# A change to a kernel

A Trainium2 kernel in raw Bass. Each change is traced through the code before it is run; then its result is given, and at the end why.

## The inputs

The reference program's inputs, by name, type and shape:

~~~text
x: float32 [32, 64, 256]
ctx_1024: float32 [32, 64, 128]
pos_1xS: int32 [1, 64]
mask_BxS2_bk0: bool [32, 64]
mask_BxS_ik0: int32 [32, 64]
L0_xattn_ln_q_g: float32 [256]
L0_xattn_ln_q_b: float32 [256]
L0_xattn_Wq: float32 [256, 1024]
L0_xattn_Wkv: float32 [128, 2048]
L0_xattn_Wo: float32 [1024, 256]
L0_xattn_attn_gate: float32 [1]
L0_xattn_ln_ff_g: float32 [256]
L0_xattn_ln_ff_b: float32 [256]
L0_xattn_W1: float32 [256, 1024]
L0_xattn_W2: float32 [1024, 256]
L0_xattn_ff_gate: float32 [1]
L1_xattn_W_mem: float32 [256, 128]
L1_xattn_W_gate: float32 [256, 512]
L1_xattn_b_gate: float32 [256]
L1_xattn_norm_w: float32 [256]
L2_xattn_ln_in_w: float32 [256]
L2_xattn_ln_post_attn_w: float32 [256]
L2_xattn_ln_post_cross_w: float32 [256]
L2_xattn_v_qkv: float32 [256, 768]
L2_xattn_l_qkv: float32 [256, 768]
L2_xattn_v_dense: float32 [256, 256]
L2_xattn_l_dense: float32 [256, 256]
L2_xattn_cq_w: float32 [256, 128]
L2_xattn_ckv_w: float32 [128, 256]
L2_xattn_cdense_w: float32 [128, 256]
L2_xattn_v_gate: float32 [256, 688]
L2_xattn_v_up: float32 [256, 688]
L2_xattn_v_down: float32 [688, 256]
L2_xattn_l_gate: float32 [256, 688]
L2_xattn_l_up: float32 [256, 688]
L2_xattn_l_down: float32 [688, 256]
L3_xattn_ln_q_g: float32 [256]
L3_xattn_ln_q_b: float32 [256]
L3_xattn_Wq: float32 [256, 1024]
L3_xattn_Wkv: float32 [128, 2048]
L3_xattn_Wo: float32 [1024, 256]
L3_xattn_attn_gate: float32 [1]
L3_xattn_ln_ff_g: float32 [256]
L3_xattn_ln_ff_b: float32 [256]
L3_xattn_W1: float32 [256, 1024]
L3_xattn_W2: float32 [1024, 256]
L3_xattn_ff_gate: float32 [1]
~~~

## The kernel

This version passes the check below. Parts that the changes do not touch are left out, as marked.

~~~python
from contextlib import ExitStack
import numpy as np
import concourse.bass as bass
from concourse import mybir
ALU = mybir.AluOpType
ACT = mybir.ActivationFunctionType
AX = mybir.AxisListType
F32 = mybir.dt.float32
F32R = mybir.dt.float32r
BF16 = mybir.dt.bfloat16
I32 = mybir.dt.int32
U8 = mybir.dt.uint8
P = 128
BATCH = 32
SEQ = 64
TOK = BATCH * SEQ
D = 256
DC = D // P
CTX = 128
TILES = TOK // P
SORTED = TILES + 1
BT = 2
BLK = BT * P
NB = TOK // BLK
BB = BLK // SEQ
HEADS = 16
PAIRS = HEADS // 2
# ... lines 28 to 56 left out
    def __init__(self, core, name, banks, jobs):
        self.banks = banks
        self.full = [core.sem(f"{name}_full{b}") for b in banks]
        self.empty = [core.sem(f"{name}_empty{b}") for b in banks]
        self.at, fills, drains = {}, [0] * len(banks), [0] * len(banks)
        for n, (job, d) in enumerate(jobs):
            b = n % len(banks)
            self.at[job] = (b, fills[b], drains[b], d)
            fills[b] += 1
            drains[b] += d
        self.fills, self.drains = fills, drains
    def bank(self, job):
        return self.banks[self.at[job][0]]
    def full_of(self, job):
        return self.full[self.at[job][0]]
    def empty_of(self, job):
        return self.empty[self.at[job][0]]
    def filled(self, job, t):
        b, fills, _, _ = self.at[job]
        return t * self.fills[b] + fills + 1
# ... lines 77 to 79 left out
    def drained(self, job, t):
        b, _, drains, d = self.at[job]
        return t * self.drains[b] + drains + d
# ... lines 83 to 89 left out
def f32(part):
    return part.bitcast(F32)
# ... lines 92 to 94 left out
class Core:
    def __init__(self, nc, ctx, dram, out):
        self.nc, self.ctx, self.dram, self.out = nc, ctx, dram, out
        def sb(name, shape, dt=F32):
            return ctx.enter_context(nc.sbuf_tensor(name, shape, dt))
# ... lines 100 to 111 left out
        self.vm = sb("vm", [P, TILES + BT])
        self.not_vm = sb("not_vm", [P, TILES + BT])
        self.rope = sb("rope", [P, 32])
        self.rank = sb("rank", [P, TILES], I32)
        self.pick = sb("pick", [P, SORTED], I32)
# ... lines 117 to 130 left out
        self.low = -(-nc.sbuf_base // 64) * 64
        self.high = nc.sbuf_top // 64 * 64
        self.psum = ctx.enter_context(nc.psum_tensor("psum", [P, 8, 512], F32))
# ... lines 134 to 145 left out
    def sem(self, name):
        self.phase_sems.append(self.nc.alloc_semaphore(name=name))
        return self.phase_sems[-1]
# ... lines 149 to 162 left out
        at = [self.low_end[n]]
        def place(name, shape, dt=F32):
            size = int(np.prod(shape[1:])) * (2 if dt == BF16 else 4)
            size = -(-size // 64) * 64
            t = self.nc.alloc_sbuf_tensor_at(f"p{n}_{name}", shape, dt, offset=at[0])
            at[0] += size
            assert at[0] <= self.high_start[n], (n, name, at[0], self.high_start[n])
            return t
# ... lines 171 to 175 left out
class NextWeights:
    def __init__(self, core, n):
        self.core, self.n = core, n
        if n < len(WEIGHTS):
            self.landed = core.sem(f"w{n}_landed")
            self.high_done = core.sem(f"w{n}_high_done")
            self.low_done = core.sem(f"w{n}_low_done")
# ... lines 183 to 189 left out
    def split(self, pool, t, ready):
        if self.n >= len(WEIGHTS):
            return
        c = CHUNK[self.n]
        h, l = self.core.weights[self.n]
        at = bass.ds(t * c, c)
        raw = self.core.w_raw[:, 0:c]
        pool.wait_ge(self.landed, 16 * t + 16)
        pool.wait_ge(ready, 1)
        pool.tensor_copy(h[:, at], raw).then_inc(self.high_done, 1)
        pool.wait_ge(self.high_done, t + 1)
        pool.tensor_tensor(l[:, at], raw, f32(h[:, at]), ALU.subtract).then_inc(self.low_done, 1)
class Norm:
    def __init__(self, core, n, kind, eps, xn, ring, last_job, ready=None):
        self.core, self.kind, self.eps, self.xn, self.ring, self.last = core, kind, eps, xn, ring, last_job
        self.stats_done = core.sem(f"n{n}_stats")
        self.mean_done = core.sem(f"n{n}_mean")
        self.var_done = core.sem(f"n{n}_var")
        self.rstd_done = core.sem(f"n{n}_rstd")
        self.xn_done = core.sem(f"n{n}_xn")
        self.steps = 1 if kind == "layer" else 3
        self.outs = 2 * BT if kind == "experts" else BT
    def stats(self, dve, t, src=None):
        c = self.core
        for k in range(BT):
            row = c.x[:, bass.ds(t * BT + k, 1), :].squeeze(1) if src is None else src[:, k, :]
# ... lines 216 to 236 left out
    def normalise(self, dve, t):
# ... lines 238 to 241 left out
        for k in range(BT):
            row = c.x[:, bass.ds(t * BT + k, 1), :].squeeze(1)
# ... lines 244 to 252 left out
    def scale_rows(self, act, t):
# ... lines 254 to 257 left out
        for k in range(BT):
            row = c.x[:, bass.ds(t * BT + k, 1), :].squeeze(1)
            act.activation(self.xn[:, k, 0, :], row, ACT.Copy, scale=c.rstd[:, k:k + 1]).then_inc(self.xn_done, 1)
class Turned:
    def __init__(self, core, n, norm, ring, jobs, y, xh, xl, gain, shift):
        self.core, self.norm, self.ring, self.jobs = core, norm, ring, jobs
        self.y, self.xh, self.xl, self.gain, self.shift = y, xh, xl, gain, shift
        self.high_done = core.sem(f"t{n}_high")
        self.split_done = core.sem(f"t{n}_split")
# ... lines 267 to 269 left out
        for j, job in enumerate(self.jobs):
# ... lines 271 to 280 left out
        for j, job in enumerate(self.jobs):
# ... lines 282 to 290 left out
    def high(self, act, t):
        n = len(self.jobs)
        for j, job in enumerate(self.jobs):
            part = slice(j * DC, (j + 1) * DC)
            act.wait_ge(self.ring.empty_of(job), self.ring.drained(job, t))
            act.activation(self.xh[:, part, :], self.y[:, part, :], ACT.Copy).then_inc(self.high_done, 1)
    def low(self, eng, t):
        n = len(self.jobs)
        for j, job in enumerate(self.jobs):
            part = slice(j * DC, (j + 1) * DC)
            eng.wait_ge(self.high_done, n * t + j + 1)
            eng.tensor_tensor(self.xl[:, part, :], self.y[:, part, :], f32(self.xh[:, part, :]), ALU.subtract)\
               .then_inc(self.split_done, 1)
    def split(self, dve, t):
        n = len(self.jobs)
        for j, job in enumerate(self.jobs):
            part = slice(j * DC, (j + 1) * DC)
            dve.wait_ge(self.ring.empty_of(job), self.ring.drained(job, t))
            dve.tensor_copy(self.xh[:, part, :], self.y[:, part, :]).then_inc(self.high_done, 1)
            dve.wait_ge(self.high_done, n * t + j + 1)
            dve.tensor_tensor(self.xl[:, part, :], self.y[:, part, :], f32(self.xh[:, part, :]), ALU.subtract)\
               .then_inc(self.split_done, 1)
# ... lines 313 to 315 left out
        for j, job in enumerate(self.jobs):
# ... lines 317 to 325 left out
        for j, job in enumerate(self.jobs):
# ... lines 327 to 340 left out
def keep_clock(pe, core, bank, n):
    for _ in range(n):
        pe.matmul(core.psum[:, bank, :], core.ident_b[:, :], wide(core.causal[:, :], 1, 8), start=True, stop=True)
class Softmax:
    def __init__(self, core, n, place, ring, read_job, banks=(0, 2)):
        self.core, self.ring, self.read_job, self.banks = core, ring, read_job, banks
        self.e = place("e", [P, BT, HEADS, SEQ])
        self.top = place("top", [P, BT, HEADS])
        self.total = place("total", [P, BT, HEADS])
        self.inverse = place("inverse", [P, BT, HEADS])
        self.scored = core.sem(f"s{n}_scored")
        self.top_done = core.sem(f"s{n}_top")
        self.less_done = core.sem(f"s{n}_less")
        self.exp_done = core.sem(f"s{n}_exp")
        self.total_done = core.sem(f"s{n}_total")
        self.inverse_done = core.sem(f"s{n}_inverse")
        self.ready = core.sem(f"s{n}_ready")
    def scores(self, k):
        at = self.banks[k]
        return self.core.psum[:, at:at + 2, :].rearrange("p b (h j) -> p (b h) j", j=SEQ)
    def less_top(self, dve, t, k):
        dve.wait_ge(self.scored, BT * t + k + 1)
        dve.tensor_reduce(self.top[:, k, :], self.scores(k), AX.X, ALU.max).then_inc(self.top_done, 1)
        dve.wait_ge(self.top_done, BT * t + k + 1)
        if not first(t):
            job = self.read_job[k]
            dve.wait_ge(self.ring.full_of(job), self.ring.filled(job, t - 1))
        dve.tensor_tensor(self.e[:, k], self.scores(k), wide(self.top[:, k, :], 2, SEQ), ALU.subtract)\
           .then_inc(self.less_done, 1)
    def exp(self, act, t, k):
        act.wait_ge(self.less_done, BT * t + k + 1)
        act.activation(self.e[:, k], self.e[:, k], ACT.Exp).then_inc(self.exp_done, 1)
    def sums(self, dve, t, k):
        dve.wait_ge(self.exp_done, BT * t + k + 1)
        dve.tensor_reduce(self.total[:, k, :], self.e[:, k], AX.X, ALU.add).then_inc(self.total_done, 1)
        dve.wait_ge(self.total_done, BT * t + k + 1)
        dve.reciprocal(self.inverse[:, k, :], self.total[:, k, :]).then_inc(self.inverse_done, 1)
    def divide(self, pool, t, k):
# ... lines 379 to 384 stand in the diff
        job = f"pt{k}{i}"
# ... lines 386 to 393 left out
        job = f"pt{k}{i}"
# ... lines 395 to 397 left out
def output_high(act, core, ring, job, dst, src, done, t):
    act.wait_ge(ring.full_of(job), ring.filled(job, t))
    act.activation(dst, src, ACT.Copy).then_inc(done, 1)
def output_low(dve, core, ring, job, dst, src, high, done, count, t):
    dve.wait_ge(done, count)
    dve.tensor_tensor(dst, src, f32(high), ALU.subtract).then_inc(ring.empty_of(job), 1)
# ... lines 404 to 406 left out
    for dst, src in zip(buf, (core.ctx_h, core.ctx_l)):
        dve.tensor_scalar(dst[:, :], f32(src[:, block_tokens(t)]), 1.0, None, ALU.mult).then_inc(sem, 1)
def setup(core):
    nc, dram = core.nc, core.dram
    place = core.placer(0)
    raw_ctx = place("raw_ctx", [P, TILES, CTX])
    mask8 = place("mask8", [P, TILES, SEQ // 4], I32)
    maskf = place("maskf", [P, TILES, SEQ])
    half_f = place("half_f", [P, P])
    types = place("types", [P, 2, TILES], I32)
    typef = place("typef", [P, 2, TILES])
# ... lines 418 to 429 stand in the diff
        return tables_sb[0:rows, a - KEPT:a - KEPT + n]
    loaded, tables, landed = core.sem("loaded"), core.sem("tables"), [core.sem(f"w0_landed{c}") for c in range(4)]
# ... lines 432 to 440 stand in the diff
    per = TILES // GROUPS
# ... lines 442 to 444 left out
    with nc.Block() as block:
# ... lines 446 to 457 left out
        def _(pool):
            pool.memset(mask8[:, :, :], 0).then_inc(blank, 1)
            pool.memset(half_f[:, :], 0.0).then_inc(blank, 1)
            pool.memset(core.x[:, TILES:TILES + BT, :], 0.0).then_inc(core.begun, 1)
            pool.memset(core.spare[:, :], 0.0).then_inc(zeroed, 1)
# ... lines 463 to 474 stand in the diff
            pool.tensor_tensor(core.hm4[:, :], core.col("hm8")[:, 0:4], core.col("hm8")[:, 4:8], ALU.add).then_inc(zeroed, 1)
            pool.tensor_tensor(core.hm8[:, :], core.col("hm16")[:, 0:8], core.col("hm16")[:, 8:16], ALU.add).then_inc(zeroed, 1)
            pool.tensor_copy(core.half_sel[:, :], half_f[:, :]).then_inc(zeroed, 1)
            pool.tensor_copy(maskf[:, :, :], mask8[:, :, :].bitcast(U8)).then_inc(mask_done, 1)
            pool.wait_ge(mask_done, 1)
            pool.memset(core.mask_row[:, TILES:TILES + BT, :], 0.0).then_inc(mask_done, 1)
            pool.tensor_scalar(core.mask_row[:, 0:TILES, :], maskf[:, :, :], -1.0, -MASKED, ALU.add, ALU.mult).then_inc(mask_done, 1)
# ... lines 482 to 484 left out
        def _(pe):
            pe.wait_ge(loaded, 16)
            pe.wait_ge(tables, 16 * 8)
            for g in range(GROUPS):
                for i in range(per):
                    done = pe.transpose(core.psum[:, g, i * P:(i + 1) * P], raw_ctx[:, g * per + i, :], core.col("ident"))
# ... lines 491 to 506 stand in the diff
            at, _ = COLS["batch_sel"]
            for rows in (slice(0, 2), slice(SEQ, SEQ + 2)):
# ... lines 509 to 522 left out
        def _(dve):
            n = 0
            def chained(ins):
                nonlocal n
                n += 1
                ins.then_inc(steps, 1)
                dve.wait_ge(steps, n)
            dve.wait_ge(tables, 16 * 8)
            chained(dve.tensor_copy(posf[:, 0, :], pos[:, :]))
            chained(dve.tensor_scalar(posf[:, 1, :], posf[:, 0, :], 0.0, float(SEQ), ALU.is_lt, ALU.mult))
            chained(dve.tensor_tensor(posf[:, 2, :], posf[:, 1, :], posf[:, 0, :], ALU.add))
            chained(dve.tensor_scalar(posf[:, 0, :], posf[:, 2, :], 0.0, float(SEQ - 1), ALU.max, ALU.min))
            dve.tensor_scalar(onehot[:, :], posf[:, 0, :], table("tcol", SEQ), None, ALU.is_equal).then_inc(rope_done, 1)
# ... lines 536 to 565 stand in the diff
                dve.tensor_tensor(l[:, part], raw_w[:, part], f32(h[:, part]), ALU.subtract).then_inc(kept, 1)
def gated_attention(core, n, gate):
    nc, psum = core.nc, core.psum
    place = core.placer(n)
# ... lines 570 to 580 left out
    pt = place("pt", [P, BT, PAIRS, P])
    oh = place("oh", [P, PAIRS, BLK], F32R)
    ol = place("ol", [P, PAIRS, BLK], F32R)
    ring_x = Ring(core, f"x{n}", (2,), [("xt", 1)])
# ... lines 585 to 588 left out
    ring2 = Ring(core, f"o{n}", (6, 7),
                 [(f"{w}{k}{i}", 1) for k in range(BT) for w in ("pt", "av") for i in range(2)])
# ... lines 591 to 594 left out
    turned = Turned(core, n, norm, ring_x, ["xt"], y, xh, xl, f"g{n}", f"b{n}")
    soft = Softmax(core, n, place, ring2, ["pt01", "pt11"], (0, 0))
    following = NextWeights(core, n + 1)
    copied, out_high, started, masked, passed, wo_high, wo_split, placed, cleared, gathered = (
        core.sem(f"{s}{n}") for s in ("copied", "out_high", "started", "masked", "passed", "wo_high", "wo_split", "placed", "cleared",
                                      "gathered"))
# ... lines 601 to 914 left out
    nc, psum = core.nc, core.psum
    place = core.placer(n)
# ... lines 917 to 924 left out
    ring = Ring(core, f"f{n}", tuple(range(6)), [("xt", 1)] + [(f"h{i}", 1) for i in range(4)] + [("w2", 1)])
# ... lines 926 to 928 left out
    turned = Turned(core, n, norm, ring, ["xt"], y, xh, xl, f"g{n}", f"b{n}")
    following = NextWeights(core, n + 1)
# ... lines 931 to 1037 left out
    nc, psum = core.nc, core.psum
    place = core.placer(n)
# ... lines 1040 to 1048 left out
    pt = place("pt", [P, BT, P])
# ... lines 1050 to 1052 left out
    ring2 = Ring(core, "m2_", (4, 5, 6, 7), [("pt", 1), ("ct", 1), ("cx", 1), ("gt", 1)])
# ... lines 1054 to 1056 left out
    following = NextWeights(core, n + 1)
    sems = ("copied", "rows_ready", "x_high", "x_split", "top_done", "exp_done", "total_done", "inverse_done", "prob_ready",
            "ct_high", "fused_done", "zeroed")
    (copied, rows_ready, x_high, x_split, top_done, exp_done, total_done, inverse_done, prob_ready,
     ct_high, fused_done, zeroed) = (core.sem(f"m_{s}") for s in sems)
# ... lines 1062 to 1128 left out
                    done = pe.transpose(psum[:, ring2.bank("pt"), tile(k)], prob[:, k, :, :], core.col("ident"))
# ... lines 1130 to 1288 left out
def add_experts(dve, core, ring, jobs, mixed, t):
    for k, job in enumerate(jobs):
        row = core.x[:, bass.ds(BT * t + k, 1), :].squeeze(1)
# ... lines 1292 to 1294 left out
    for k, job in enumerate(jobs):
        row = core.x[:, bass.ds(BT * t + k, 1), :].squeeze(1)
# ... lines 1297 to 1301 left out
def self_attention(core, n):
    nc, psum = core.nc, core.psum
    place = core.placer(n)
    XC = 2 * DC
    HD = D // HEADS
# ... lines 1307 to 1312 left out
    pt = place("pt", [P, BT, PAIRS, P])
    oh, ol = (place(s, [P, DC, BLK], F32R) for s in ("oh", "ol"))
    ring_x = Ring(core, "sx_", (0, 1), [("xv", 1), ("xo", 1)])
    ring1 = Ring(core, "s1_", (4, 5), [("qk0", 1), ("qk1", 1), ("rt0", 2), ("v0", 2), ("rt1", 2), ("v1", 2)])
    ring2 = Ring(core, "s2_", (6, 7),
                 [("pt00", 1), ("pt01", 1), ("av0", 1), ("pt10", 1), ("pt11", 1), ("av1", 1), ("d0", 1), ("d1", 1)])
# ... lines 1319 to 1321 left out
    turned = Halved(core, n, norm, ring_x, ["xv", "xo"], None, xh, xl, f"g{n}", None)
    soft = Softmax(core, n, place, ring2, ["pt01", "pt11"])
    following = NextWeights(core, n + 1)
# ... lines 1325 to 1330 stand in the diff
            sweep(sp, lambda: following.load(sp, 0), lambda u: following.load(sp, u), lambda: None)
        @block.gpsimd
        def _(pool):
            def rotate(t):
                for k in range(BT):
                    pool.wait_ge(ring1.empty_of(f"qk{k}"), ring1.drained(f"qk{k}", t))
                    pool.tensor_tensor(turned_qk[:, k, :], by_cos[:, k, :], by_sin[:, k, :], ALU.add).then_inc(rotated, 1)
            def late(t):
                rotate(t)
                norm.invert(pool, t + 1)
# ... lines 1341 to 1349 stand in the diff
        def _(pe):
# ... lines 1351 to 1406 left out
            def project_out(t, k):
                job = f"d{k}"
                pe.wait_ge(ring2.empty_of(f"av{k}"), ring2.drained(f"av{k}", t))
# ... lines 1410 to 1414 left out
            def turn_rows(t):
# ... lines 1416 to 1421 stand in the diff
                keep_clock(pe, core, 7, 3)
                for k in range(BT):
                    project_qk(0, k)
                keep_clock(pe, core, 7, 6)
                turn_qk(0, 0)
                project_values(0, 0)
                turn_qk(0, 1)
                score(0, 0)
                project_values(0, 1)
# ... lines 1431 to 1437 stand in the diff
                project_qk(u, 1)
# ... lines 1439 to 1448 left out
                for k in range(BT):
# ... lines 1450 to 1456 stand in the diff
                for k in range(BT):
# ... lines 1458 to 1513 left out
        def _(dve):
# ... lines 1515 to 1520 left out
            def rotate(t, k):
# ... lines 1522 to 1531 left out
                dve.tensor_tensor(sin[:, :, half:HD], src[:, :, 0:half], wide(core.rope[:, HD + half:2 * HD], 1, heads), ALU.mult)\
                   .then_inc(ring1.empty_of(job), 1)
            def outputs(t, k):
# ... lines 1535 to 1540 stand in the diff
                turned.low_of_bank(dve, 0)
                for k in range(BT):
                    rotate(0, k)
                norm.stats(dve, 1)
                norm.normalise(dve, 1)
                dve.wait_ge(cleared, 1)
                keep_values(copy, 1, 0, 0)
                soft.less_top(dve, 0, 0)
                keep_values(copy, 1, 0, 1)
                soft.less_top(dve, 0, 1)
# ... lines 1551 to 1556 stand in the diff
                outputs(u - 1, 0)
                rotate(u, 1)
# ... lines 1559 to 1565 left out
                soft.sums(dve, u, 0)
# ... lines 1567 to 1572 stand in the diff
            sweep(dve, head, step, tail)
def cross_attention(core, n):
    nc, psum = core.nc, core.psum
    place = core.placer(n)
    HD = P // HEADS
# ... lines 1578 to 1586 left out
    pt = place("pt", [P, BT, PAIRS, P])
    oh, ol = (place(s, [P, BLK], F32R) for s in ("oh", "ol"))
    ring_x = Ring(core, "cx_", (4,), [("xt", 1)])
    ring1 = Ring(core, "c1_", (5,), [("q", 1), ("v0", 2), ("v1", 2)])
    ring_k = Ring(core, "ck_", (4, 5), [("k0", 1), ("k1", 1)])
    ring2 = Ring(core, "c2_", (6, 7),
                 [("pt00", 1), ("pt01", 1), ("pt10", 1), ("pt11", 1), ("av0", 1), ("av1", 1), ("cd", 1)])
    cq = [w.rearrange("p (c m) -> p c m", c=DC) for w in core.weight(n, "cq")]
# ... lines 1595 to 1603 stand in the diff
        def _(sp):
            sweep(sp, lambda: following.load(sp, 0), lambda u: following.load(sp, u), lambda: None)
        @block.gpsimd
        def _(pool):
            def bring_context(t):
                if not first(t):
                    pool.wait_ge(ring1.full_of("v1"), ring1.filled("v1", t - 1))
                for dst, src in zip((ch_b, cl_b), (core.ctx_h, core.ctx_l)):
                    pool.tensor_copy(dst[:, :], f32(src[:, block_tokens(t)])).then_inc(copied, 1)
            def scatter(t):
                pool.wait_ge(ring2.empty_of("cd"), ring2.drained("cd", t))
# ... lines 1615 to 1636 stand in the diff
            def project_keys(t):
                for job, before, last in (("k0", ring_x, "xt"), ("k1", ring1, "v1")):
                    if not first(t):
                        pe.wait_ge(before.empty_of(last), before.drained(last, t if job == "k0" else t - 1))
# ... lines 1641 to 1669 left out
            def weigh(t, k):
                job = f"av{k}"
                for i in range(2):
# ... lines 1673 to 1688 stand in the diff
                done.then_inc(ring2.full_of("cd"), 1)
            def turn_rows(t):
                if first(t):
                    pe.wait_ge(ring_k.empty_of("k0"), ring_k.drained("k0", 0))
                else:
                    pe.wait_ge(ring_k.empty_of("k0"), ring_k.drained("k0", t - 1))
                turned.transpose(pe, t)
            def head():
# ... lines 1697 to 1707 left out
                keep_clock(pe, core, 7, 6)
# ... lines 1709 to 1723 stand in the diff
                weigh(u - 1, 1)
                project_values(u, 1)
                project_keys(u + 1)
# ... lines 1727 to 1733 stand in the diff
                    weigh(NB - 1, k)
                project_out(NB - 1)
            sweep(pe, head, step, tail)
        def keep_values(copy, b, t, k):
            job = f"v{k}"
            src = psum[64 * b:64 * b + 64, ring1.bank(job), 0:P].rearrange("p (a e s d) -> p a e s d", a=4, e=2, s=2)
            for s in range(2):
                dst = vals[64 * s:64 * s + 64, 2 * k + b, :, :].rearrange("p a (e w) -> p a e w", e=2)
                copy(job, ring1.filled(job, t) if s == 0 else None, dst[:, :, :, s * HD:(s + 1) * HD], src[:, :, :, s, :], s == 1)
        @block.scalar
        def _(act):
# ... lines 1745 to 1754 left out
            def spread_keys(t):
                act.wait_ge(ring_k.full_of("k0"), ring_k.filled("k0", t))
                src = psum[:, ring_k.bank("k0"), 0:BLK].rearrange("p (b j) -> p b j", b=BB)
                for h in range(SHARE):
# ... lines 1759 to 1765 stand in the diff
                turned.scale(act, 0)
                turned.high(act, 0)
                keep_queries(0)
                norm.scale_rows(act, 1)
                act.wait_ge(cleared, 1)
                keep_values(copy, 0, 0, 0)
                soft.exp(act, 0, 0)
                turned.scale(act, 1)
# ... lines 1774 to 1782 stand in the diff
                soft.exp(act, u, 0)
                keep_output(u - 1, 0)
                keep_values(copy, 0, u, 0)
                turned.scale(act, u + 1)
# ... lines 1787 to 1795 stand in the diff
                    keep_output(NB - 1, k)
            sweep(act, head, step, tail)
        @block.vector
        def _(dve):
# ... lines 1800 to 1805 left out
            def spread_keys(t):
                dve.wait_ge(ring_k.full_of("k1"), ring_k.filled("k1", t))
                src = psum[:, ring_k.bank("k1"), 0:BLK].rearrange("p (b j) -> p b j", b=BB)
# ... lines 1809 to 1816 stand in the diff
                dve.tensor_tensor(rows, psum[:, ring2.bank("cd"), :].rearrange("p (k d) -> p k d", k=BT), rows, ALU.add)\
                   .then_inc(ring2.empty_of("cd"), 1)
            def head():
                norm.stats(dve, 0)
                spread_keys(0)
                turned.low(dve, 0)
                norm.stats(dve, 1)
                dve.wait_ge(cleared, 1)
# ... lines 1825 to 1847 stand in the diff
                    outputs(NB - 1, k)
                residual(NB - 1)
            sweep(dve, head, step, tail)
def experts(core, n):
    nc, psum = core.nc, core.psum
    place = core.placer(n)
# ... lines 1854 to 1862 left out
    ring_x = Ring(core, "ex_", (0,), [("xt", 1)])
# ... lines 1864 to 1866 left out
    turned = Turned(core, n, norm, ring_x, ["xt"], None, xh, xl, f"g{n}", None)
    following = NextWeights(core, n + 1)
# ... lines 1869 to 1997 left out
                    done = dve.scalar_tensor_tensor(xl[:, t % 2, c, :], psum[:, ring_x.bank("xt"), c * BLK:(c + 1) * BLK],
                                                    core.col(f"g{n}")[:, c:c + 1], f32(xh[:, t % 2, c, :]), ALU.mult, ALU.subtract)
# ... lines 2000 to 2033 left out
        core = Core(nc, ctx, dram, out)
# ... lines 2035 to 2052 left out
def _pack(a):
# ... lines 2054 to 2078 left out
        at, n = COLS[name]
# ... lines 2080 to 2094 left out
    inv = (1.0 / 10000.0 ** (np.arange(0, 16, 2, dtype=np.float32) / 16)).astype(np.float32)
    ang = np.outer(np.arange(SEQ, dtype=np.float32), inv).astype(np.float32)
    at, _ = COLS["cossin"]
# ... lines 2098 to 2104 left out
    after = np.concatenate([types[:, 1:], np.zeros((BATCH, 1), types.dtype)], 1)
# ... lines 2106 to 2110 left out
def kernel(**inputs):
# ... lines 2112 to 2115 left out
    dram = {k: nc.dram_tensor(f"in_{k}", v.shape, mybir.dt.from_np(v.dtype), kind="ExternalInput").ap() for k, v in packed.items()}
# ... lines 2117 to 2120 left out
~~~

## The check

Each version is built for the chip and then run in the instruction-level simulator with its race detector on. The run must end, and the outputs must be finite and agree with the reference within bounds. A version can fail by a data race, a semaphore race, a deadlock, NaN or inf, wrong values, a read of memory that it has not written, or a refusal by the build. The simulator fills memory that was never written with NaN and refuses most reads of bytes that still belong to an earlier tile.

## Change 1, to the kernel above

~~~diff
--- before.py
+++ after.py
@@ -379,6 +379,31 @@
         pool.wait_ge(self.inverse_done, BT * t + k + 1)
         pool.tensor_tensor(self.e[:, k], self.e[:, k], wide(self.inverse[:, k, :], 2, SEQ), ALU.mult)\
             .then_inc(self.ready, 1)
+class Undivided(Softmax):
+    def __init__(self, core, n, place, ring, read_job, head_cols, banks=(0, 2)):
+        super().__init__(core, n, place, ring, read_job, banks)
+        self.inv, self.out = (place(s, [P, BT, head_cols]) for s in ("inv", "out"))
+        self.ready = self.exp_done
+        self.inv_done = core.sem(f"s{n}_inv")
+        self.out_high = core.sem(f"s{n}_out_high")
+        self.out_low = core.sem(f"s{n}_out_low")
+    def divide_output(self, dve, t, k, job, n):
+        at = self.core.psum[:, self.ring.bank(job), :]
+        dve.wait_ge(self.ring.full_of(job), self.ring.filled(job, t))
+        dve.wait_ge(self.out_low, BT * t + k + 1)
+        dve.reciprocal(self.inv[:, k, :], at[:, n:2 * n]).then_inc(self.inv_done, 1)
+        dve.wait_ge(self.inv_done, BT * t + k + 1)
+        dve.tensor_tensor(self.out[:, k, :], at[:, 0:n], self.inv[:, k, :], ALU.mult).then_inc(self.ring.empty_of(job), 1)
+    def high(self, act, t, k, job, dst):
+        act.wait_ge(self.ring.empty_of(job), self.ring.drained(job, t))
+        act.activation(dst, self.out[:, k, :], ACT.Copy).then_inc(self.out_high, 1)
+    def begin(self, pool):
+        pool.sem_inc(self.out_low, BT)
+    def low_ready(self, t, k):
+        return BT + BT * t + k + 1
+    def low(self, pool, t, k, dst, high):
+        pool.wait_ge(self.out_high, BT * t + k + 1)
+        pool.tensor_tensor(dst, self.out[:, k, :], f32(high), ALU.subtract).then_inc(self.out_low, 1)
 def turn_probabilities(pe, core, soft, ring, t, k):
     pe.wait_ge(soft.ready, BT * t + k + 1)
     for i in range(2):
@@ -418,12 +443,6 @@
     pos = place("pos", [SEQ, P], I32)
     posf = place("posf", [SEQ, 3, P])
     onehot = place("onehot", [SEQ, P])
-    row_i = place("row_i", [P, P], I32)
-    row, later, ones, is_v, is_o = (place(s, [P, P]) for s in ("row", "later", "ones", "is_v", "is_o"))
-    totals = place("totals", [P, 2, P])
-    thr, sel = (place(s, [P, SORTED]) for s in ("thr", "sel"))
-    count, base, base_rows = (place(s, [P, 1]) for s in ("count", "base", "base_rows"))
-    rank_v, rank_o = (place(s, [P, TILES]) for s in ("rank_v", "rank_o"))
     tables_sb = place("tables", [P, NCOLS - KEPT])
     def table(name, rows=P):
         a, n = COLS[name]
@@ -432,9 +451,8 @@
     x_landed = core.sem("x_landed")
     turned, kept = core.sem("ctx_turned"), core.sem("ctx_kept")
     w_high, ctx_high, steps, rope_done = core.sem("w0_high"), core.sem("ctx_high"), core.sem("setup_steps"), core.sem("rope_done")
-    tanh_done, zeroed = core.sem("tanh_done"), core.sem("pad_zeroed")
+    tanh_done, zeroed, sel_done = core.sem("tanh_done"), core.sem("pad_zeroed"), core.sem("sel_done")
     mask_done, pool_low, blank = core.sem("mask_done"), core.sem("w0_pool_low"), core.sem("blank")
-    rows_made, types_set, summed, total_kept, ranked = (core.sem(s) for s in ("rows_made", "types_set", "summed", "total_kept", "ranked"))
     n_chunks = len(landed)
     wc = (WCOLS[0] - W_ATT["wo"]) // n_chunks
     GROUPS = 4
@@ -463,12 +481,6 @@
             pool.memset(f32(core.ctx_pad), 0.0).then_inc(zeroed, 1)
             pool.memset(core.vm[:, TILES:TILES + BT], 0.0).then_inc(zeroed, 1)
             pool.memset(core.not_vm[:, TILES:TILES + BT], 0.0).then_inc(zeroed, 1)
-            pool.iota(row_i[:, :], [[1, P]], base=0, channel_multiplier=0).then_inc(rows_made, 1)
-            pool.memset(ones[:, :], 1.0).then_inc(rows_made, 1)
-            pool.memset(is_v[:, :], 0.0).then_inc(rows_made, 1)
-            pool.memset(is_o[:, :], 0.0).then_inc(rows_made, 1)
-            pool.wait_ge(rows_made, 4)
-            pool.tensor_copy(row[:, :], row_i[:, :]).then_inc(rows_made, 1)
             pool.wait_ge(tables, 16 * 8)
             pool.tensor_copy(core.ident_b[:, :], core.col("ident")).then_inc(zeroed, 1)
             pool.tensor_copy(core.causal[:, :], table("causal")).then_inc(zeroed, 1)
@@ -491,16 +503,6 @@
                 done.then_inc(turned, 1)
             pe.wait_ge(rope_done, 1)
             pe.matmul(core.psum[:, 4, 0:32], onehot[:, :], table("cossin", SEQ), start=True, stop=True).then_inc(turned, 1)
-            pe.wait_ge(types_set, 4)
-            for i, kind in enumerate((is_v, is_o)):
-                done = pe.matmul(core.psum[:, 5, i * P:(i + 1) * P], kind[:, :], ones[:, :], start=True, stop=True)
-            done.then_inc(summed, 1)
-            pe.wait_ge(total_kept, 1)
-            for i, kind in enumerate((is_v, is_o)):
-                at = slice(i * TILES, (i + 1) * TILES)
-                pe.matmul(core.psum[:, 6, at], later[:, :], kind[:, 0:TILES], start=True, stop=False)
-                pe.matmul(core.psum[:, 6, at], totals[:, i, :], later[:, 0:TILES], start=False, stop=True)
-            pe.matmul(core.psum[:, 6, 2 * TILES:2 * TILES + 1], totals[:, 0, :], ones[:, 0:1], start=True, stop=True).then_inc(summed, 1)
         @block.scalar
         def _(act):
             act.wait_ge(blank, 2)
@@ -536,30 +538,13 @@
             chained(dve.tensor_copy(typef[:, :, :], types[:, :, :]))
             chained(dve.tensor_scalar(typef[:, :, :], typef[:, :, :], 1.0, None, ALU.is_equal))
             chained(dve.tensor_tensor(core.vm[:, 0:TILES], typef[:, 0, :], typef[:, 1, :], ALU.mult))
-            chained(dve.tensor_scalar(core.not_vm[:, 0:TILES], core.vm[:, 0:TILES], -1.0, 1.0, ALU.mult, ALU.add))
-            dve.wait_ge(rows_made, 5)
-            dve.tensor_copy(is_v[:, 0:TILES], core.vm[:, 0:TILES]).then_inc(types_set, 1)
-            dve.tensor_copy(is_o[:, 0:TILES], core.not_vm[:, 0:TILES]).then_inc(types_set, 1)
-            dve.tensor_scalar(later[:, :], row[:, :], table("tcol"), None, ALU.is_gt).then_inc(types_set, 1)
-            dve.tensor_scalar(thr[:, :], row[:, 0:SORTED], float(P), None, ALU.mult).then_inc(types_set, 1)
+            dve.tensor_scalar(core.not_vm[:, 0:TILES], core.vm[:, 0:TILES], -1.0, 1.0, ALU.mult, ALU.add).then_inc(sel_done, 1)
             for g in range(GROUPS):
                 part = slice(g * per * P, (g + 1) * per * P)
                 dve.wait_ge(ctx_high, g + 1)
                 dve.tensor_tensor(core.ctx_l[:, part], core.psum[:, g, :], f32(core.ctx_h[:, part]), ALU.subtract).then_inc(kept, 1)
             dve.wait_ge(turned, GROUPS + 1)
             dve.tensor_copy(core.rope[:, :], core.psum[:, 4, 0:32]).then_inc(kept, 1)
-            dve.wait_ge(summed, 1)
-            dve.tensor_copy(totals[:, :, :], core.psum[:, 5, 0:2 * P]).then_inc(total_kept, 1)
-            dve.wait_ge(summed, 2)
-            chained(dve.tensor_copy(count[:, :], core.psum[:, 6, 2 * TILES:2 * TILES + 1]))
-            chained(dve.tensor_scalar(sel[:, :], thr[:, :], count[:, 0:1], None, ALU.is_lt))
-            dve.tensor_scalar(core.pick[:, :], sel[:, :], -1.0, 1.0, ALU.mult, ALU.add).then_inc(ranked, 1)
-            chained(dve.tensor_reduce(base[:, :], sel[:, :], AX.X, ALU.add))
-            chained(dve.tensor_scalar(base_rows[:, :], base[:, :], float(P), None, ALU.mult))
-            chained(dve.tensor_tensor(rank_v[:, :], core.psum[:, 6, 0:TILES], core.vm[:, 0:TILES], ALU.mult))
-            chained(dve.scalar_tensor_tensor(rank_o[:, :], core.psum[:, 6, TILES:2 * TILES], base_rows[:, 0:1], core.not_vm[:, 0:TILES],
-                                             ALU.add, ALU.mult))
-            dve.tensor_tensor(core.rank[:, :], rank_v[:, :], rank_o[:, :], ALU.add).then_inc(ranked, 1)
             for c in range(1, n_chunks):
                 part = slice(c * wc, (c + 1) * wc)
                 dve.wait_ge(w_high, c + 1)
@@ -1325,6 +1310,13 @@
     probs = lambda c, s: 4 * (s // 2) + 2 * c + s % 2
     rotated, out_high, cleared, mixed, passed = (core.sem(f"{s}{n}") for s in ("rotated", "out_high", "cleared", "mixed", "passed"))
     tile = lambda k: slice(k * P, (k + 1) * P)
+    row_i, at_i = place("row_i", [P, P], I32), place("at_i", [P, 1], I32)
+    row, later, ones, is_v, is_o = (place(s, [P, P]) for s in ("row", "later", "ones", "is_v", "is_o"))
+    at_f, count, base, base_rows = (place(s, [P, 1]) for s in ("at_f", "count", "base", "base_rows"))
+    totals = place("totals", [P, 2, P])
+    thr, sel = (place(s, [P, SORTED]) for s in ("thr", "sel"))
+    rank_v, rank_o = (place(s, [P, TILES]) for s in ("rank_v", "rank_o"))
+    rows_made, types_set, summed, total_kept, ranked = (core.sem(s) for s in ("rows_made", "types_set", "summed", "total_kept", "ranked"))
     with nc.Block() as block:
         @block.sync
         def _(sp):
@@ -1341,9 +1333,24 @@
                 following.split(pool, t, cleared)
                 soft.divide(pool, t, 0)
                 soft.divide(pool, t, 1)
+            def set_types():
+                pool.iota(row_i[:, :], [[1, P]], base=0, channel_multiplier=0).then_inc(rows_made, 1)
+                pool.iota(at_i[:, :], [[0, 1]], base=0, channel_multiplier=1).then_inc(rows_made, 1)
+                pool.memset(is_v[:, :], 0.0).then_inc(rows_made, 1)
+                pool.memset(is_o[:, :], 0.0).then_inc(rows_made, 1)
+                pool.memset(ones[:, :], 1.0).then_inc(types_set, 1)
+                pool.wait_ge(rows_made, 4)
+                pool.tensor_copy(row[:, :], row_i[:, :]).then_inc(rows_made, 1)
+                pool.tensor_copy(at_f[:, :], at_i[:, :]).then_inc(rows_made, 1)
+                pool.tensor_copy(is_v[:, 0:TILES], core.vm[:, 0:TILES]).then_inc(types_set, 1)
+                pool.tensor_copy(is_o[:, 0:TILES], core.not_vm[:, 0:TILES]).then_inc(types_set, 1)
+                pool.wait_ge(rows_made, 6)
+                pool.tensor_tensor(later[:, :], row[:, :], at_f[:, 0:1].broadcast_to([P, P]), ALU.is_gt).then_inc(types_set, 1)
+                pool.tensor_scalar(thr[:, :], row[:, 0:SORTED], float(P), None, ALU.mult).then_inc(types_set, 1)
             def head():
                 norm.invert(pool, 0)
                 pool.memset(vals[:, :, :, :, :], 0.0).then_inc(cleared, 1)
+                set_types()
                 late(0)
             sweep(pool, head, late, lambda: None)
         @block.tensor
@@ -1416,6 +1423,18 @@
                 if not first(t):
                     pe.wait_ge(soft.less_done, BT * t - BT + 1)
                 turned.transpose(pe, t)
+            def sum_types():
+                pe.wait_ge(types_set, 5)
+                for i, kind in enumerate((is_v, is_o)):
+                    done = pe.matmul(psum[:, 7, i * P:(i + 1) * P], kind[:, :], ones[:, :], start=True, stop=True)
+                done.then_inc(summed, 1)
+            def rank_types():
+                pe.wait_ge(total_kept, 1)
+                for i, kind in enumerate((is_v, is_o)):
+                    at = slice(i * TILES, (i + 1) * TILES)
+                    pe.matmul(psum[:, 3, at], later[:, :], kind[:, 0:TILES], start=True, stop=False)
+                    pe.matmul(psum[:, 3, at], totals[:, i, :], later[:, 0:TILES], start=False, stop=True)
+                pe.matmul(psum[:, 3, 2 * TILES:2 * TILES + 1], totals[:, 0, :], ones[:, 0:1], start=True, stop=True).then_inc(summed, 1)
             def head():
                 keep_clock(pe, core, 7, 12)
                 turn_rows(0)
@@ -1431,7 +1450,7 @@
                 score(0, 1)
                 keep_clock(pe, core, 7, 6)
                 turn_rows(1)
-                keep_clock(pe, core, 7, 6)
+                sum_types()
             def step(u):
                 project_qk(u, 0)
                 turn_probabilities(pe, core, soft, ring2, u - 1, 0)
@@ -1450,7 +1469,8 @@
                     project_out(u - 1, k)
             def tail():
                 pe.wait_ge(soft.less_done, BT * NB)
-                keep_clock(pe, core, 3, 14)
+                rank_types()
+                keep_clock(pe, core, 2, 10)
                 for k in range(BT):
                     turn_probabilities(pe, core, soft, ring2, NB - 1, k)
                     weigh(NB - 1, k)
@@ -1535,6 +1555,22 @@
                 output_low(dve, core, ring2, f"av{k}", ol[:, :, tile(k)],
                            psum[:, ring2.bank(f"av{k}"), 0:D].rearrange("p (c t) -> p c t", c=DC), oh[:, :, tile(k)], out_high,
                            BT * t + k + 1, t)
+            def rank_rows():
+                dve.wait_ge(summed, 2)
+                dve.tensor_copy(count[:, :], psum[:, 3, 2 * TILES:2 * TILES + 1]).then_inc(ranked, 1)
+                dve.tensor_tensor(rank_v[:, :], psum[:, 3, 0:TILES], core.vm[:, 0:TILES], ALU.mult).then_inc(ranked, 1)
+                dve.wait_ge(ranked, 2)
+                dve.tensor_scalar(sel[:, :], thr[:, :], count[:, 0:1], None, ALU.is_lt).then_inc(ranked, 1)
+                dve.wait_ge(ranked, 3)
+                dve.tensor_scalar(core.pick[:, :], sel[:, :], -1.0, 1.0, ALU.mult, ALU.add).then_inc(ranked, 1)
+                dve.tensor_reduce(base[:, :], sel[:, :], AX.X, ALU.add).then_inc(ranked, 1)
+                dve.wait_ge(ranked, 5)
+                dve.tensor_scalar(base_rows[:, :], base[:, :], float(P), None, ALU.mult).then_inc(ranked, 1)
+                dve.wait_ge(ranked, 6)
+                dve.scalar_tensor_tensor(rank_o[:, :], psum[:, 3, TILES:2 * TILES], base_rows[:, 0:1], core.not_vm[:, 0:TILES],
+                                         ALU.add, ALU.mult).then_inc(ranked, 1)
+                dve.wait_ge(ranked, 7)
+                dve.tensor_tensor(core.rank[:, :], rank_v[:, :], rank_o[:, :], ALU.add).then_inc(ranked, 1)
             def head():
                 norm.stats(dve, 0)
                 norm.normalise(dve, 0)
@@ -1551,6 +1587,8 @@
                 turned.low_of_bank(dve, 1)
                 for k in range(BT):
                     soft.sums(dve, 0, k)
+                dve.wait_ge(summed, 1)
+                dve.tensor_copy(totals[:, :, :], psum[:, 7, 0:2 * P]).then_inc(total_kept, 1)
             def step(u):
                 rotate(u, 0)
                 norm.stats(dve, u + 1)
@@ -1567,6 +1605,7 @@
                 add_experts(dve, core, ring2, ("d0", "d1"), mixed, u - 1)
                 soft.sums(dve, u, 1)
             def tail():
+                rank_rows()
                 for k in range(BT):
                     outputs(NB - 1, k)
                 add_experts(dve, core, ring2, ("d0", "d1"), mixed, NB - 1)
@@ -1595,9 +1634,10 @@
     ckv, cd = core.weight(n, "ckv"), core.weight(n, "cd")
     norm = Norm(core, n, "rms", "eps6", xn, ring_x, "xt")
     turned = Turned(core, n, norm, ring_x, ["xt"], y, xh, xl, f"g{n}", None)
-    soft = Softmax(core, n, place, ring2, ["pt01", "pt11"])
+    soft = Undivided(core, n, place, ring2, ["pt01", "pt11"], P)
+    per_head = place("per_head", [P, 2, 2, 2, HD])
     following = NextWeights(core, n + 1)
-    copied, out_high, cleared, passed = (core.sem(f"{s}{n}") for s in ("copied", "out_high", "cleared", "passed"))
+    copied, cleared, passed, selected = (core.sem(f"{s}{n}") for s in ("copied", "cleared", "passed", "selected"))
     tile = lambda k: slice(k * P, (k + 1) * P)
     with nc.Block() as block:
         @block.sync
@@ -1615,22 +1655,34 @@
                 for i in range(BT * t, BT * t + BT):
                     pool.indirect_dma_start(core.sorted_in[:, :], bass.IndirectOffsetOnAxis(ap=core.rank[:, i:i + 1], axis=0),
                                             core.x[:, i, :], None).then_inc(core.scattered, 16)
+            def low_outputs(t):
+                for k in range(BT):
+                    soft.low(pool, t, k, ol[:, tile(k)], oh[:, tile(k)])
             def late(t):
                 bring_context(t)
                 norm.invert(pool, t + 1)
-                following.split(pool, t, cleared)
+                if t:
+                    low_outputs(t - 1)
+                turned.low(pool, t + 1)
                 if t >= 2:
                     scatter(t - 2)
-                soft.divide(pool, t, 0)
-                soft.divide(pool, t, 1)
+                following.split(pool, t, cleared)
             def head():
                 norm.invert(pool, 0)
                 pool.memset(vals[:, :, :, :], 0.0).then_inc(cleared, 1)
+                pool.memset(per_head[:, :, :, :, :], 0.0).then_inc(selected, 1)
+                soft.begin(pool)
+                pool.wait_ge(selected, 1)
+                for e in range(2):
+                    for s in range(2):
+                        pool.memset(per_head[64 * s:64 * s + 64, e, e, s, :], 1.0).then_inc(selected, 1)
+                pool.wait_ge(selected, 5)
                 late(0)
             head()
             for t in range(1, NB):
                 late(t)
             scatter(NB - 2)
+            low_outputs(NB - 1)
             scatter(NB - 1)
         @block.tensor
         def _(pe):
@@ -1673,16 +1725,20 @@
                     pe.wait_ge(ring2.empty_of(f"pt{k}{i}"), ring2.drained(f"pt{k}{i}", t))
                 pe.wait_ge(ring1.empty_of(f"v{k}"), ring1.drained(f"v{k}", t))
                 pe_wait_free(pe, ring2, job, t)
+                pe.wait_ge(selected, 5)
                 for b in range(2):
                     for e in range(2):
                         for s in range(4):
                             done = pe.matmul(psum[32 * s:32 * s + 32, ring2.bank(job), b * SEQ:(b + 1) * SEQ],
                                              vals[:, 2 * k + b, s, 32 * e:32 * e + 32], pt[:, k, 2 * s + e, b * SEQ:(b + 1) * SEQ],
                                              start=e == 0, stop=e == 1)
+                for e in range(2):
+                    for s in range(4):
+                        done = pe.matmul(psum[32 * s:32 * s + 32, ring2.bank(job), P:2 * P], per_head[:, e, :, :, :],
+                                         pt[:, k, 2 * s + e, :], start=e == 0, stop=e == 1)
                 done.then_inc(ring2.full_of(job), 1)
             def project_out(t):
-                for k in range(BT):
-                    pe.wait_ge(ring2.empty_of(f"av{k}"), ring2.drained(f"av{k}", t))
+                pe.wait_ge(soft.out_low, soft.low_ready(t, BT - 1))
                 pe_wait_free(pe, ring2, "cd", t)
                 for k in range(BT):
                     done = three(pe, psum[:, ring2.bank("cd"), k * D:(k + 1) * D], [o[:, tile(k)] for o in (oh, ol)], cd, True, True)
@@ -1709,15 +1765,15 @@
                 project_keys(1)
             def step(u):
                 pe.wait_ge(soft.less_done, BT * u - BT + 1)
-                keep_clock(pe, core, 0, 8)
+                keep_clock(pe, core, 0, 4)
                 project_queries(u)
-                keep_clock(pe, core, 1, 3)
+                keep_clock(pe, core, 1, 2)
                 score(u, 0)
                 turn_probabilities(pe, core, soft, ring2, u - 1, 0)
                 score(u, 1)
                 turn_probabilities(pe, core, soft, ring2, u - 1, 1)
                 pe.wait_ge(ring_k.empty_of("k0"), ring_k.drained("k0", u))
-                keep_clock(pe, core, ring_x.bank("xt"), 4)
+                keep_clock(pe, core, ring_x.bank("xt"), 2)
                 weigh(u - 1, 0)
                 project_values(u, 0)
                 turn_rows(u + 1)
@@ -1727,7 +1783,7 @@
                 project_out(u - 1)
             def tail():
                 pe.wait_ge(soft.less_done, BT * NB)
-                keep_clock(pe, core, 3, 8)
+                keep_clock(pe, core, 3, 2)
                 for k in range(BT):
                     turn_probabilities(pe, core, soft, ring2, NB - 1, k)
                 for k in range(BT):
@@ -1759,7 +1815,7 @@
                     done = act.activation(keys[:, :, h, :], src, ACT.Copy, scale=core.hm8[:, h:h + 1])
                 done.then_inc(ring_k.empty_of("k0"), 1)
             def keep_output(t, k):
-                output_high(act, core, ring2, f"av{k}", oh[:, tile(k)], psum[:, ring2.bank(f"av{k}"), 0:P], out_high, t)
+                soft.high(act, t, k, f"av{k}", oh[:, tile(k)])
             def head():
                 spread_keys(0)
                 norm.scale_rows(act, 0)
@@ -1774,9 +1830,9 @@
                 turned.high(act, 1)
                 keep_values(copy, 0, 0, 1)
                 spread_keys(1)
-                soft.exp(act, 0, 1)
             def step(u):
                 keep_queries(u)
+                soft.exp(act, u - 1, 1)
                 keep_probabilities(act, core, ring2, pt, u - 1, 0)
                 norm.scale_rows(act, u + 1)
                 keep_probabilities(act, core, ring2, pt, u - 1, 1)
@@ -1787,9 +1843,9 @@
                 turned.high(act, u + 1)
                 keep_output(u - 1, 1)
                 keep_values(copy, 0, u, 1)
-                soft.exp(act, u, 1)
                 spread_keys(u + 1)
             def tail():
+                soft.exp(act, NB - 1, 1)
                 for k in range(BT):
                     keep_probabilities(act, core, ring2, pt, NB - 1, k)
                 for k in range(BT):
@@ -1809,8 +1865,7 @@
                 dve.tensor_tensor(keys[:, :, SHARE:, :], wide(src, 2, SPREAD - SHARE), wide(wide(core.hm8[:, SHARE:], 2, SEQ), 1, BB),
                                   ALU.mult).then_inc(ring_k.empty_of("k1"), 1)
             def outputs(t, k):
-                output_low(dve, core, ring2, f"av{k}", ol[:, tile(k)], psum[:, ring2.bank(f"av{k}"), 0:P], oh[:, tile(k)], out_high,
-                           BT * t + k + 1, t)
+                soft.divide_output(dve, t, k, f"av{k}", P)
             def residual(t):
                 rows = core.x[:, block_tiles(t), :]
                 dve.wait_ge(ring2.full_of("cd"), ring2.filled("cd", t))
@@ -1825,23 +1880,17 @@
                 soft.less_top(dve, 0, 0)
                 soft.less_top(dve, 0, 1)
                 keep_values(copy, 1, 0, 0)
-                soft.sums(dve, 0, 0)
-                turned.low(dve, 1)
                 keep_values(copy, 1, 0, 1)
                 spread_keys(1)
-                soft.sums(dve, 0, 1)
             def step(u):
                 norm.stats(dve, u + 1)
                 soft.less_top(dve, u, 0)
                 soft.less_top(dve, u, 1)
                 outputs(u - 1, 0)
                 keep_values(copy, 1, u, 0)
-                soft.sums(dve, u, 0)
                 outputs(u - 1, 1)
                 keep_values(copy, 1, u, 1)
-                turned.low(dve, u + 1)
                 spread_keys(u + 1)
-                soft.sums(dve, u, 1)
                 residual(u - 1)
             def tail():
                 for k in range(BT):
~~~

### Trace

1. The diff in order.
- `Undivided`: new SBUF `inv`, `out`; semaphores `inv_done`, `out_high`, `out_low`; `ready` becomes `exp_done`.
- `setup`: the ranking tiles, iota, matmuls in PSUM banks 5 and 6 and the DVE chain go; `not_vm` now increments `sel_done`.
- `self_attention`: ranking tiles and five semaphores arrive. Pool gets `set_types`; PE gets `sum_types` (bank 7, head) and `rank_types` (bank 3, tail); DVE gets a copy of bank 7 at the end of head, and `rank_rows` in tail.
- `cross_attention`: `Undivided`, `per_head`, `selected`. Pool takes `turned.low` and the output lows. `weigh` adds sums in columns P:2P. `exp(.,1)` moves a step later on ACT, `sums` and `divide` disappear, and the `keep_clock` counts shrink.

2. `out_low` by numbers. `begin` adds 2. `divide_output` for t=0 waits for 1 and 2. At t=1, k=0 it waits for 3, which is 2 plus low(0,0), the last reader of `out[:,0]`. For a middle t=3, k=1 it wants 8 = 2+6, met by low(2,1). `low_ready(t,1)` = 2t+4 = begin plus 2(t+1) lows, at t=NB-1=7 it is 18. ACT's read of `out` precedes Pool's through `out_high`. The `inv` tile is rewritten only after that same chain, which includes the earlier multiply's `empty_of` increment. The counts agree.

3. Are the operands of the new cross code legal? The reciprocal reads one PSUM input, the multiply one PSUM and one SBUF input. Pool's output lows and new memsets touch only `out`, `oh`, `ol` and `per_head`. Its `turned.low` reads `y` and `xh`; where cross places `y` is left out, though ACT's `high` and Pool treat it as an SBUF split source.

4. Denominators: HD=8, so `per_head[:, e, :, :, :]` has 2*2*8=32 columns, matching the output `32*s:32*s+32`. Column 16e'+8s'+d is one only for e'=e and rows 64s'..64s'+63, so each output row sums one head's 64 keys. The start flag is at e=0 and accumulation at e=1. The Trainium skill (PSUM page) says the first matmul clears bits over the bank and the quadrants it writes, not data. The finished value columns need no more adding, and each quadrant s has its own start. Values stay intact.

5. Moved `turned.low` in cross: could ACT's `turned.scale(u+1)` overwrite `y` before Pool has read it for u? Scale needs the transposes of `turn_rows(u+1)`, issued after `project_queries(u)`, which consumes `xl` of u. Its `split_done` wait is in left-out lines, but the split must be awaited there for the product to be right. The first low stays on DVE, the second is on Pool; PE consumes the first in between.

6. Deadlock in cross at u=1? ACT runs `keep_queries(1)`, then exp(0,1), then the probabilities. PE issues `project_queries(1)`, score(1,0), turns (0,0), score(1,1), then waits for exp(0,1). DVE's `less_top(1,1)` waits for pt11 of t=0, which follows. Pool's `low_outputs(0)` waits for `keep_output(0,1)`, after `turn_rows(2)` and `weigh(0,1)`, both before `project_out(0)` on PE. In tail exp(7,1) comes first and `low_outputs(7)` precedes scatter(7). No cycle appears.

7. `set_types` counts. `rows_made`: two iotas and two memsets give 4, two copies give 6. `types_set`: ones, is_v, is_o, later, thr give 5, which is PE's wait. `vm` and `not_vm` come from the earlier phase. The removed `rows_made` and `types_set` waits in setup went with their increments. New tiles take 512+64+2560+256+1024+256+128 = 4800 bytes; the remaining space cannot be formed, since other places are left out.

8. `rank_types` in tail: bank 3 belongs to scores(1), banks 2 and 3. `less_done` at BT*NB=16 shows the last subtraction has read it. Then `keep_clock` uses bank 2, another bank. `rank_rows` waits `summed` 2; its chain count, ranks 2, 3, 5, 6, 7, matches the increments. The last `rank` write is used in a later phase.

9. `sum_types` in head writes bank 7, columns 0..255, and increments `summed`. DVE reads it with `dve.wait_ge(summed, 1)` and `dve.tensor_copy(totals[:, :, :], psum[:, 7, 0:2 * P]).then_inc(total_kept, 1)`. Who writes bank 7 next? `ring2` is (6, 7) with jobs pt00, pt01, so pt01 is the first job of bank 7: fills 0, drains 0. PE's `step(1)` is `project_qk(1, 0)` and then `turn_probabilities(pe, core, soft, ring2, 0, 0)`, whose i=1 trip transposes into bank 7.

10. Which wait could hold that transpose until DVE has copied? `ready` at 1: Pool's `divide(0,0)`, which waits `inverse_done` 1 from `soft.sums(dve, 0, 0)`. On DVE the order is sums(0,0), sums(0,1), wait `summed`, copy. So `ready` 1 can arrive before the copy. The ring's own wait is at zero drains for the first fill, since nothing before it in the table uses bank 7; the private use by `sum_types` is not a job of the ring.

11. Does `project_qk(1, 0)` carry the order? It needs x split for t=1, which is `turned.low_of_bank(dve, 1)`, ahead of sums, and bank 4 of `ring1`, drained by rt1 of t=0. DVE's next ring increments come in `rotate(1, 0)`, after PE's qk0 of u=1, so they cannot be a precondition. `total_kept` is awaited only in `rank_types`, in tail. Program order on PE orders the sum matmuls before the transpose, but not DVE's read before it. The page on PSUM adds that a PE write and a VectorE read of one bank and quadrant at once collide. The old final `keep_clock(…, 7, 6)` had no reader, so it was harmless; this matmul has one.

12. Would the data survive by timing? DVE still has sums(0,1), two full passes, before the copy, while PE needs only divide(0,0). The overwrite may well come first, spoiling `totals`; either way nothing orders the pair.

13. Weighing: cross changes count out, ranking in tail counts out. The PSUM bank 7 read of `totals` against the pt01 transpose of t=0 is unordered on every schedule and comes early, before wrong ranks could be compared. The remaining doubt is a hidden wait in the left-out lines. The forecast is a data race.

Verdict before the run: it fails with a data race (chance of passing: 8 in 100).

### Result

The version was refused by the build.

~~~text
AssertionError: tensor_tensor on nc.gpsimd: is_gt with in0 dt.float32, in1 dt.float32 and out dt.float32 has no Pool-engine datapath: with a floating-point out the Pool engine runs only pow, or add, subtract and mult on floating-point inputs (neuron-cc: NCC_IBIR766 "the Pool engine only supports pow/add/subtract/mult for float TensorTensor", or NCC_IXCG966 / NCC_IXCG083 when in0 is a 32- or 64-bit integer); use nc.vector.tensor_tensor
  line 1355, in _: sweep(pool, head, late, lambda: None)
  line 86, in sweep: head()
  line 1353, in head: set_types()
  line 1348, in set_types: pool.tensor_tensor(later[:, :], row[:, :], at_f[:, 0:1].broadcast_to([P, P]), ALU.is_gt).then_inc(types_set, 1)
~~~

## Trying a fix

The build refuses the last but one operation of Pool's `set_types`: `pool.tensor_tensor` forms `later` with `ALU.is_gt`, with `row`, the `at_f` broadcast and `later` all float32. The message allows Pool only pow, or add, subtract and mult on float inputs, when the output is float. The change set this off by moving the comparison from DVE in `setup` to Pool; step 7 counted its increment without checking the operation. A repair can form `later` on DVE after `rows_made` reaches 6 and keep the fifth `types_set` increment. DVE's place before `wait_ge(summed, 1)` serves: PE needs that fifth count before it can give `summed` 1. The old `tensor_scalar` form takes `at_f[:, 0:1]` directly. The other printed Pool `tensor_tensor` calls use add, subtract or mult.

~~~diff
--- before.py
+++ after.py
@@ -1346,5 +1346,4 @@
                 pool.tensor_copy(is_o[:, 0:TILES], core.not_vm[:, 0:TILES]).then_inc(types_set, 1)
                 pool.wait_ge(rows_made, 6)
-                pool.tensor_tensor(later[:, :], row[:, :], at_f[:, 0:1].broadcast_to([P, P]), ALU.is_gt).then_inc(types_set, 1)
                 pool.tensor_scalar(thr[:, :], row[:, 0:SORTED], float(P), None, ALU.mult).then_inc(types_set, 1)
             def head():
@@ -1588,4 +1587,6 @@
                 for k in range(BT):
                     soft.sums(dve, 0, k)
+                dve.wait_ge(rows_made, 6)
+                dve.tensor_scalar(later[:, :], row[:, :], at_f[:, 0:1], None, ALU.is_gt).then_inc(types_set, 1)
                 dve.wait_ge(summed, 1)
                 dve.tensor_copy(totals[:, :, :], psum[:, 7, 0:2 * P]).then_inc(total_kept, 1)
~~~

The refused operation is gone, and `types_set` still reaches 5: four from Pool and one from DVE. Pool reaches `rows_made` 6 before `late(0)`, and DVE's comparison waits for nothing PE does after `sum_types`, so no cycle is added. The build should proceed. The race of steps 9 to 11 on PSUM bank 7, which the refusal hid, remains: `ready` 1 can come before DVE copies `totals`. A data race is therefore the likely outcome. Chance of passing: 8 in 100.

The patched version failed with a data race.

~~~text
PsumBankConflict: PSUM bank conflict (core 0): DVE READ(psum) and the earlier PE WRITE(psum) both use PSUM bank 7, partitions 0-31, and nothing orders them: the earlier instruction is PE instruction #3768 and engine DVE is only synchronized with PE instructions through #3750. Two engines may not access one 2048-byte PSUM bank within the same 32-partition quadrant at the same time, reads included and whether or not their bytes overlap (here partitions 0-127 on PE and 0-127 on DVE): the bank is one single-ported RAM per partition and the hardware does not arbitrate. On trn2 the NEFF runs to completion and NRT reports TRAINIUM_NC_ERROR_TYPE_PSUM_COLLISION (NRT_EXEC_COMPLETED_WITH_ERR, code 1004), a colliding read can return corrupted data and a colliding Activation or DVE write is mostly dropped; measured for every pairing of a PE write, an Activation read or write and a DVE read or write in one block, clean across quadrants and across banks. Order the two with a semaphore wait, or put them on different banks. (neuron-cc's scheduler fences such pairs, in a pass concourse does not run; T
~~~

### A second try, on top of the first

The first fault is gone: the build passes, and the race that the refusal hid now shows, as steps 9 to 11 found. The message names a DVE read and an earlier PE write of PSUM bank 7, with DVE synchronized only through PE instruction 3750, while the write is 3768. DVE's read likely is the `totals` copy behind `summed` 1, and PE's write the `pt01` transposes of t=0. Their `ready` 1 needs only `sums(0,0)`, while the copy follows `sums(0,1)`; `total_kept` is first awaited in the tail. The repair can hold PE's next bank 7 write until the copy is done. A `total_kept` wait at the end of `sum_types` does this for every later write, without touching the ring's counts. The message is cut after its advice to order or separate the accesses.

~~~diff
--- before.py
+++ after.py
@@ -1428,4 +1428,5 @@
                     done = pe.matmul(psum[:, 7, i * P:(i + 1) * P], kind[:, :], ones[:, :], start=True, stop=True)
                 done.then_inc(summed, 1)
+                pe.wait_ge(total_kept, 1)
             def rank_types():
                 pe.wait_ge(total_kept, 1)
~~~

The copy's own increment now precedes every later PE write to bank 7. Before the copy DVE needs the lows and sums of its head, whose PE inputs are all issued before `sum_types` waits, so no cycle appears in printed lines; ACT's left-out head is likely the same. The later wait in `rank_types` stays true. Remaining risks are bank 3 in the tail and the reworked cross attention, where nothing has run yet. Chance of passing: 66 in 100.

The patched version passed the check.

The pass confirms both repairs together in the simulator; the patched version was not run on a chip. The patch cures both faults but orders more than needed: at the end of `sum_types` PE also holds `project_qk(1, 0)` and the pt00 transposes, which do not use bank 7, until `totals` is copied. That overlap, and `later` on Pool, are given up. The second forecast's view of ACT's head guessed at left-out lines.

## Why change 1 failed

The build stops at a float32 comparison on Pool. The tiles are float32 because `place` defaults to F32. The rule that decides the case, that Pool's `tensor_tensor` has no such comparison when the output is floating-point, comes from the message. Before the change the Vector engine built `later` in `setup` with `dve.tensor_scalar(later[:, :], row[:, :], table("tcol"), None, ALU.is_gt)`, which passes the build. No semaphore or schedule plays a part in the refusal.

The second fault is a missing order between the two accesses, which a semaphore wait or a different bank would mend. The Trainium skill's PSUM page says that a TensorE write and a VectorE read may not use one bank and quadrant at once. The use of a bank outside its `Ring` has no count there, so the ring's own waits do not put the next fill after that use's reader. Here no other wait did so either. Before the change the sums lay in banks 5 and 6 during `setup`, and nothing read what `keep_clock` wrote to bank 7.

On a chip. The build refuses this version, so no program exists and nothing reaches a chip.

The trace in hindsight. Step 7 went wrong. It counted `later` as one of five `types_set` increments and never asked whether Pool can run `ALU.is_gt` on float32 tiles. Step 3 asked about legality only for the cross-attention code and checked memories, not operations. The printed code gave a reason to ask: the other printed `pool.tensor_tensor` calls use only add, subtract or mult, and the diff moved the comparison off `dve`, where it had been a `tensor_scalar`.

Steps 9 to 11 found a real second fault, which the first try's run showed once the refusal was gone. Step 12 overstates the work before the copy: `sums(0, 1)` is one full pass, the `tensor_reduce` over `self.e[:, k]`, and a `reciprocal` of only 16 values per partition. Step 13 should have ranked the race behind a refusal, since the build comes before any run. In the patched version PE waits for `total_kept` 1 before its head ends, so before the first transpose of probabilities.

To carry over. When an instruction is moved from the Vector engine to Pool, check its ALU operation together with the input and output dtypes against what Pool supports, as well as its memories and semaphore counts. A comparison in a Pool `tensor_tensor` with a floating-point output is refused by the build. When a PSUM bank is borrowed outside its ring, check that some wait orders the next writer of the same bank and quadrant after the borrower's reader. If none does, add one or use another bank.
